# A change to a kernel

A Trainium2 kernel in Tile for eight cores. Each change is traced through the code before it is run; then its result is given, and at the end why.

## The inputs

From the reference program:

~~~python
kernel_name = 'mk_adj_resnorm_d2_adj_r2_7e97f9'
_drawn_inputs = setup_float32
def setup_float32(seed: int=0):
    np.random.seed(seed)
    _w = jnp.asarray
    def _rec_inputs():
        import jax
        import jax.numpy as jnp
        _gk = jax.random.key(0)
        x = -0.000929 + 1 * jax.random.normal(jax.random.fold_in(_gk, 1), (8192, 64), jnp.float32)
        _w = (1.0 + jnp.arange(8192, dtype=jnp.float32)) ** (-0.5)
        _w = _w / _w.mean()
        _pij = jnp.clip(0.000244141 * _w[:, None] * _w[None, :], 0.0, 1.0)
        _a = jax.random.uniform(jax.random.fold_in(_gk, 2), (8192, 8192)) < _pij
        _af = _a.astype(jnp.float32)
        adj = _af
        return (x, adj)
    x, adj = _rec_inputs()
    def _L0_gnn_setup():
        import jax, jax.numpy as jnp
        import numpy as np
        N, D_IN, D_OUT = (8192, 64, 64)
        AVG_DEG = 32.0
        L2_EPS = 1e-12
        key = jax.random.key(0)
        kx, ka, kw, kb = jax.random.split(key, 4)
        X = jax.random.normal(kx, (N, D_IN), dtype=jnp.float32)
        adj = (jax.random.uniform(ka, (N, N)) < AVG_DEG / N).astype(jnp.float32)
        bound = 1.0 / np.sqrt(2 * D_IN)
        W = jax.random.uniform(kw, (2 * D_IN, D_OUT), dtype=jnp.float32, minval=-bound, maxval=bound)
        b = jax.random.uniform(kb, (D_OUT,), dtype=jnp.float32, minval=-bound, maxval=bound)
        return {'X': X, 'adj': adj, 'W': W, 'b': b}
    _L0_gnn_all = _L0_gnn_setup()
    _L0_gnn_in = {k: v for k, v in _L0_gnn_all.items() if k in ('W', 'b')}
    del _L0_gnn_all
    def _L1_gnn_setup():
        import jax, jax.numpy as jnp
        import numpy as np
        HOP = 2
        N = 8192
        HIDDEN = 64
        key = jax.random.key(0)
        k1, k2, k3 = jax.random.split(key, 3)
        user_embs = jax.random.normal(k1, (N, HIDDEN), dtype=jnp.float32)
        adj = jax.random.uniform(k2, (N, N), dtype=jnp.float32)
        limit = float(np.sqrt(6.0 / (2 * HIDDEN + HIDDEN)))
        W = jax.random.uniform(k3, (HOP, 2 * HIDDEN, HIDDEN), dtype=jnp.float32, minval=-limit, maxval=limit)
        return {'user_embs': user_embs, 'adj': adj, 'W': W}
    _L1_gnn_all = _L1_gnn_setup()
    _L1_gnn_in = {k: v for k, v in _L1_gnn_all.items() if k in ('W',)}
    del _L1_gnn_all
    return {'x': x, 'adj': adj, 'L0_gnn_W': _L0_gnn_in['W'], 'L0_gnn_b': _L0_gnn_in['b'], 'L1_gnn_W': _L1_gnn_in['W']}
def setup_float32(seed=0):
    import zlib
    import numpy as np
    out = dict(_drawn_inputs(seed))
    spreads = {}
    factors = {}
    for name, (base, spread) in spreads.items():
        noise = np.random.default_rng([zlib.crc32(name.encode()), seed]).standard_normal(out[name].shape)
        drawn = base * np.exp(spread * noise) if base else spread * noise
        out[name] = jnp.asarray(drawn.astype(out[name].dtype))
    for name, factor in factors.items():
        out[name] = (out[name] * factor).astype(out[name].dtype)
    return out
def setup_inputs():
    return {k: jnp.asarray(v).astype(jnp.bfloat16) for k, v in setup_float32(0).items()}
~~~

## The kernel

This version passes the check below.

~~~python
from concourse import mybir
import concourse.bass as bass
from concourse.masks import make_identity
F32 = mybir.dt.float32
BF = mybir.dt.bfloat16
I32 = mybir.dt.int32
ACT = mybir.ActivationFunctionType
OP = mybir.AluOpType
R = 8
C = 4
CH = 256
KT = 64
D = 64
def input_shard_spec():
    shard = ("core_a", "core_b", "hbm")
    return {"adj": (shard, None), "x": (shard, None)}
def kernel(tc, ins, outs):
    nc = tc.nc
    adj, x, out = ins["adj"], ins["x"], outs[0]
    W0, b0, W1 = ins["L0_gnn_W"], ins["L0_gnn_b"], ins["L1_gnn_W"]
    with (
        tc.sbuf_pool(name="big", bufs=1) as big,
        tc.sbuf_pool(name="stage", bufs=3) as stage,
        tc.sbuf_pool(name="wk", bufs=2) as wk,
        tc.psum_pool(name="ps", bufs=1) as ps,
    ):
        xo = big.tile([128, C, 2, D], BF, name="xo")
        nc.sync.dma_start(out=xo[:], in_=x[:, :].rearrange("(c p s) d -> p c (s d)", c=C, s=2))
        x0 = big.tile([128, R, C * 2 * D], BF, name="x0")
        x1r = [big.tile([128, R, 2 * D], BF, name=f"x1r{c}") for c in range(C)]
        x2r = [big.tile([128, R, 2 * D], BF, name=f"x2r{c}") for c in range(C)]
        outr = x1r
        AT = [big.tile([128, KT, CH], BF, name=f"AT{c}") for c in range(C)]
        ident = big.tile([128, 128], BF, name="ident")
        make_identity(nc, ident[:])
        ones = big.tile([128, 32], BF, name="ones")
        nc.vector.memset(ones[:], 1.0)
        sel = big.tile([128, 1], F32, name="sel")
        nc.vector.memset(sel[:], 1.0 / 32.0)
        nhalf = big.tile([128, 2], F32, name="nhalf")
        nc.vector.memset(nhalf[:], -0.5)
        def wagg(src, nm):
            t = big.tile([128, D], BF, name=nm)
            nc.scalar.dma_start(out=t[0:64, :], in_=src)
            nc.scalar.dma_start(out=t[64:128, :], in_=src)
            return t
        def wx(src, nm):
            t = big.tile([128, 2, D], BF, name=nm)
            nc.vector.memset(t[:], 0.0)
            nc.scalar.dma_start(out=t[0:64, 0, :], in_=src)
            nc.scalar.dma_start(out=t[64:128, 1, :], in_=src)
            return t
        w0t, w0b = wx(W0[0:64, :], "w0t"), wx(W0[64:128, :], "w0b")
        w0a = wagg(W0[64:128, :], "w0a")
        w1a = [wagg(W1[k, 0:64, :], f"w1a{k}") for k in range(2)]
        w1x = [wx(W1[k, 64:128, :], f"w1x{k}") for k in range(2)]
        bias = big.tile([128, D], BF, name="bias")
        nc.scalar.dma_start(out=bias[:], in_=b0.partition_broadcast(128) if hasattr(b0, "partition_broadcast") else b0[:].partition_broadcast(128))
        groups = [list(range(8))]
        with tc.collective(
            replica_groups=groups,
            shared_outs=[x0[:], *[t[:] for t in (*x1r, *x2r)]],
            sems=1 + 3 * C,
        ) as cc:
            sems = list(cc.sems)
            def share(dst, src):
                s = sems.pop(0)
                n = cc.remote_dma_broadcast_einops(dst, src, remote_sem=s, repeat="R p f -> S p R f")
                cc.wait_inc(s, n, acquire=[dst])
            share(x0[:], xo[:].rearrange("p c s d -> p (c s d)"))
            def transposed(src, nm, c):
                t = ps.tile([128, 128], BF, name="tp", tag="epi")
                nc.tensor.transpose(t[:], src, ident[:])
                o = big.tile([128, 128], BF, name=f"{nm}{c}")
                nc.vector.tensor_copy(out=o[:], in_=t[:])
                return o
            xT, z0, x1T, x2T = [], [], [None] * C, [None] * C
            x1f = [big.tile([128, 2, D], F32, name=f"x1f{c}") for c in range(C)]
            for c in range(C):
                xT.append(transposed(xo[:, c].rearrange("p s d -> p (s d)"), "xT", c))
                zp = ps.tile([128, 2, D], F32, name="zp", tag="epi")
                for s in range(2):
                    nc.tensor.matmul(zp[:, s, :], lhsT=xT[c][:], rhs=w0t[:, s, :], start=True, stop=True)
                z = big.tile([128, 2, D], F32, name=f"z0{c}")
                nc.vector.tensor_tensor(out=z[:], in0=zp[:], in1=bias[:].unsqueeze(1).broadcast_to([128, 2, D]), op=OP.add)
                z0.append(z)
            def rsqrt(dst, src, add, lo):
                nc.vector.tensor_scalar(out=dst, in0=src, scalar1=add, scalar2=lo, op0=OP.add, op1=OP.max)
                nc.gpsimd.tensor_tensor(out=dst, in0=dst, in1=nhalf[:], op=OP.pow)
            def layernorm(dst, v):
                st = wk.tile([128, 2, 6], F32, name="st")
                mv = wk.tile([128, 2, 2], F32, name="mv")
                for s in range(2):
                    nc.vector.bn_stats(out=st[:, s, :], in_=v[:, s, :])
                    nc.vector.bn_aggr(out=mv[:, s, :], in_=st[:, s, :])
                rs = wk.tile([128, 2], F32, name="rs")
                rsqrt(rs[:], mv[:, :, 1], 1e-5, 0.0)
                for s in range(2):
                    nc.vector.tensor_scalar(
                        out=dst[:, s, :], in0=v[:, s, :], scalar1=mv[:, s, 0:1], scalar2=rs[:, s : s + 1],
                        op0=OP.subtract, op1=OP.mult,
                    )
            def epi0(c, agg):
                aT = wk.tile([128, CH], BF, name="aT")
                nc.scalar.copy(out=aT[:], in_=agg[:, 0, :])
                dT = wk.tile([128, CH], F32, name="dT")
                nc.vector.tensor_copy(out=dT[:], in_=agg[:, 1, :])
                zp = ps.tile([128, 2, D + 2], F32, name="zq", tag="epi")
                for s in range(2):
                    sl = slice(s * 128, (s + 1) * 128)
                    nc.tensor.matmul(zp[:, s, 0:D], lhsT=xT[c][:], rhs=w0b[:, s, :], start=True, stop=False)
                    nc.tensor.matmul(zp[:, s, 0:D], lhsT=aT[:, sl], rhs=w0a[:], start=False, stop=True)
                    nc.tensor.matmul(zp[:, s, D : D + 1], lhsT=dT[:, sl], rhs=sel[:], start=True, stop=True)
                dg = wk.tile([128, 2], F32, name="dg")
                nc.vector.tensor_scalar(out=dg[:], in0=zp[:, :, D], scalar1=1.0, scalar2=1.0, op0=OP.add, op1=OP.max)
                nc.vector.reciprocal(out=dg[:], in_=dg[:])
                z = wk.tile([128, 2, D], F32, name="z")
                for s in range(2):
                    nc.vector.scalar_tensor_tensor(
                        out=z[:, s, :], in0=zp[:, s, 0:D], scalar=dg[:, s : s + 1], in1=z0[c][:, s, :], op0=OP.mult, op1=OP.add
                    )
                rl = wk.tile([128, 2, D], F32, name="rl")
                sq = wk.tile([128, 2, D], F32, name="sq")
                ss = wk.tile([128, 2], F32, name="ss")
                nc.vector.tensor_scalar(out=rl[:], in0=z[:], scalar1=0.0, scalar2=None, op0=OP.max)
                for s in range(2):
                    nc.vector.scalar_tensor_tensor(
                        out=sq[:, s, :], in0=z[:, s, :], scalar=0.0, in1=z[:, s, :], op0=OP.max, op1=OP.mult,
                        accum_out=ss[:, s : s + 1],
                    )
                rsqrt(ss[:], ss[:], 0.0, 1e-24)
                v = wk.tile([128, 2, D], F32, name="v")
                for s in range(2):
                    nc.vector.scalar_tensor_tensor(
                        out=v[:, s, :], in0=rl[:, s, :], scalar=ss[:, s : s + 1], in1=xo[:, c, s, :], op0=OP.mult, op1=OP.add
                    )
                layernorm(x1f[c], v)
                xb = big.tile([128, 2 * D], BF, name=f"x1b{c}")
                nc.scalar.copy(out=xb[:], in_=x1f[c][:].rearrange("p s d -> p (s d)"))
                share(x1r[c][:], xb[:])
                x1T[c] = transposed(xb[:], "x1T", c)
            for c in range(C):
                agg = ps.tile([128, 2, CH], F32, name="agg")
                for h in range(2):
                    aa = []
                    for b in range(2):
                        a = stage.tile([128, 4096], BF, name="a")
                        for q in range(4):
                            r0 = CH * c + 128 * (q % 2) + 64 * b + q // 2
                            nc.sync.dma_start(
                                out=a[32 * q : 32 * q + 32, :],
                                in_=adj[r0 : r0 + 63 : 2, 4096 * h : 4096 * h + 4096],
                            )
                        aa.append(a)
                    for g2 in range(2):
                        tq = [ps.tile([128, 2, 16, 64], BF, name=f"tq{k}") for k in range(2)]
                        kt0 = (h * 2 + g2) * 16
                        for k in range(16):
                            kt = kt0 + k - h * 32
                            col = (kt // 2) * 256 + kt % 2
                            for b in range(2):
                                for q in range(4):
                                    nc.tensor.transpose(
                                        tq[q // 2][:, q % 2, k, b * 32 : b * 32 + 32],
                                        aa[b][32 * q : 32 * q + 32, col : col + 255 : 2],
                                        ident[32 * q : 32 * q + 32, 32 * q : 32 * q + 32],
                                    )
                        for k in range(2):
                            o = AT[c][:, kt0 : kt0 + 16, :].bitcast(I32).rearrange("p k (q w) -> p q k w", q=4)[:, 2 * k : 2 * k + 2]
                            i = tq[k][:].bitcast(I32)
                            if k == 0:
                                nc.vector.tensor_copy(out=o, in_=i)
                            else:
                                nc.scalar.copy(out=o, in_=i)
                        for kt in range(kt0, kt0 + 16):
                            r, j = kt // 8, kt % 8
                            hp = (kt % 2) * 64
                            nc.tensor.matmul(
                                agg[hp : hp + 64, 0, :], lhsT=x0[:, r, j * D : (j + 1) * D], rhs=AT[c][:, kt, :],
                                start=kt < 2, stop=kt >= KT - 2, skip_group_check=True,
                            )
                        for kt in range(kt0, kt0 + 16):
                            qp = (kt % 4) * 32
                            nc.tensor.matmul(
                                agg[qp : qp + 32, 1, :], lhsT=ones[:], rhs=AT[c][:, kt, :],
                                start=False, stop=kt >= KT - 4, skip_group_check=True,
                            )
                epi0(c, agg)
            def hop(k, xr, tags):
                acc = [ps.tile([128, 2, CH], F32, name=f"acc{k}{j}", tag=tags[j]) for j in range(2)]
                for cp in range(C):
                    for c in range(C):
                        for r in range(R):
                            for s in range(2):
                                hp = s * 64
                                nc.tensor.matmul(
                                    acc[c // 2][hp : hp + 64, c % 2, :],
                                    lhsT=xr[cp][:, r, s * D : (s + 1) * D],
                                    rhs=AT[c][:, r * 8 + cp * 2 + s, :],
                                    start=(c % 2 == 0 and cp == 0 and r == 0), stop=(cp == C - 1 and r == R - 1),
                                    skip_group_check=True,
                                )
                return acc
            def zed(c, k, acc, xTc):
                aT = wk.tile([128, CH], BF, name="aT")
                nc.vector.tensor_copy(out=aT[:], in_=acc[c // 2][:, c % 2, :])
                zp = ps.tile([128, 2, D], F32, name="zp", tag="epi")
                for s in range(2):
                    sl = slice(s * 128, (s + 1) * 128)
                    nc.tensor.matmul(zp[:, s, :], lhsT=xTc[:], rhs=w1x[k][:, s, :], start=True, stop=False)
                    nc.tensor.matmul(zp[:, s, :], lhsT=aT[:, sl], rhs=w1a[k][:], start=False, stop=True)
                return zp
            acc = hop(0, x1r, ["acc0", "acc1"])
            for c in range(C):
                zp = zed(c, 0, acc, x1T[c])
                xb = big.tile([128, 2 * D], BF, name=f"x2b{c}")
                nc.scalar.activation(out=xb[:], in_=zp[:].rearrange("p s d -> p (s d)"), func=ACT.Tanh)
                share(x2r[c][:], xb[:])
                x2T[c] = transposed(xb[:], "x2T", c)
            acc = hop(1, x2r, ["tq0", "tq1"])
            for c in range(C):
                zp = zed(c, 1, acc, x2T[c])
                x3 = wk.tile([128, 2, D], F32, name="x3")
                nc.scalar.activation(out=x3[:], in_=zp[:], func=ACT.Tanh)
                v = wk.tile([128, 2, D], F32, name="v")
                nc.vector.tensor_tensor(out=v[:], in0=x3[:], in1=x1f[c][:], op=OP.add)
                ob = big.tile([128, 2, D], BF, name=f"ob{c}")
                layernorm(ob, v)
                share(outr[c][:], ob[:].rearrange("p s d -> p (s d)"))
                nc.sync.dma_start(
                    out=out[:, :].rearrange("(r c p s) d -> c p r (s d)", r=R, c=C, s=2)[c], in_=outr[c][:]
                )
~~~

## The check

Each version is built for the chip and then run in the instruction-level simulator with its race detector on. The run must end, and the outputs must be finite and agree with the reference within bounds. A version can fail by a data race, a semaphore race, a deadlock, NaN or inf, wrong values, a read of memory that it has not written, or a refusal by the build. The simulator fills memory that was never written with NaN and refuses most reads of bytes that still belong to an earlier tile. Tile gives a tile its slot at its first write; tiles of one tag take their slots in the order in which the code first writes them, while other ready work may be reordered; a deadlock over slots is found when the kernel is built.

## Change 1, to the kernel above

~~~diff
--- before.py
+++ after.py
@@ -20,15 +20,17 @@
     W0, b0, W1 = ins["L0_gnn_W"], ins["L0_gnn_b"], ins["L1_gnn_W"]
     with (
         tc.sbuf_pool(name="big", bufs=1) as big,
-        tc.sbuf_pool(name="stage", bufs=3) as stage,
+        tc.sbuf_pool(name="stage", bufs=4) as stage,
         tc.sbuf_pool(name="wk", bufs=2) as wk,
         tc.psum_pool(name="ps", bufs=1) as ps,
     ):
         xo = big.tile([128, C, 2, D], BF, name="xo")
         nc.sync.dma_start(out=xo[:], in_=x[:, :].rearrange("(c p s) d -> p c (s d)", c=C, s=2))
         x0 = big.tile([128, R, C * 2 * D], BF, name="x0")
-        x1r = [big.tile([128, R, 2 * D], BF, name=f"x1r{c}") for c in range(C)]
-        x2r = [big.tile([128, R, 2 * D], BF, name=f"x2r{c}") for c in range(C)]
+        x1b_ = big.tile([128, C, R, 2 * D], BF, name="x1r")
+        x1r = [x1b_[:, c] for c in range(C)]
+        x2b_ = x0[:].rearrange("p r f -> p (r f)").rearrange("p (c r f) -> p c r f", c=C, r=R)
+        x2r = [x2b_[:, c] for c in range(C)]
         outr = x1r
         AT = [big.tile([128, KT, CH], BF, name=f"AT{c}") for c in range(C)]
         ident = big.tile([128, 128], BF, name="ident")
@@ -59,7 +61,7 @@
         groups = [list(range(8))]
         with tc.collective(
             replica_groups=groups,
-            shared_outs=[x0[:], *[t[:] for t in (*x1r, *x2r)]],
+            shared_outs=[x0[:], x1b_[:]],
             sems=1 + 3 * C,
         ) as cc:
             sems = list(cc.sems)
@@ -74,7 +76,7 @@
                 o = big.tile([128, 128], BF, name=f"{nm}{c}")
                 nc.vector.tensor_copy(out=o[:], in_=t[:])
                 return o
-            xT, z0, x1T, x2T = [], [], [None] * C, [None] * C
+            xT, z0, x1T, x2T, x1b = [], [], [None] * C, [None] * C, [None] * C
             x1f = [big.tile([128, 2, D], F32, name=f"x1f{c}") for c in range(C)]
             for c in range(C):
                 xT.append(transposed(xo[:, c].rearrange("p s d -> p (s d)"), "xT", c))
@@ -100,11 +102,13 @@
                         out=dst[:, s, :], in0=v[:, s, :], scalar1=mv[:, s, 0:1], scalar2=rs[:, s : s + 1],
                         op0=OP.subtract, op1=OP.mult,
                     )
-            def epi0(c, agg):
+            def epi0_evict(agg):
                 aT = wk.tile([128, CH], BF, name="aT")
                 nc.scalar.copy(out=aT[:], in_=agg[:, 0, :])
                 dT = wk.tile([128, CH], F32, name="dT")
                 nc.vector.tensor_copy(out=dT[:], in_=agg[:, 1, :])
+                return aT, dT
+            def epi0(c, aT, dT):
                 zp = ps.tile([128, 2, D + 2], F32, name="zq", tag="epi")
                 for s in range(2):
                     sl = slice(s * 128, (s + 1) * 128)
@@ -137,70 +141,74 @@
                 layernorm(x1f[c], v)
                 xb = big.tile([128, 2 * D], BF, name=f"x1b{c}")
                 nc.scalar.copy(out=xb[:], in_=x1f[c][:].rearrange("p s d -> p (s d)"))
-                share(x1r[c][:], xb[:])
-                x1T[c] = transposed(xb[:], "x1T", c)
-            for c in range(C):
-                agg = ps.tile([128, 2, CH], F32, name="agg")
-                for h in range(2):
-                    aa = []
-                    for b in range(2):
-                        a = stage.tile([128, 4096], BF, name="a")
-                        for q in range(4):
-                            r0 = CH * c + 128 * (q % 2) + 64 * b + q // 2
-                            nc.sync.dma_start(
-                                out=a[32 * q : 32 * q + 32, :],
-                                in_=adj[r0 : r0 + 63 : 2, 4096 * h : 4096 * h + 4096],
+                share(x1r[c], xb[:])
+                x1b[c] = xb
+            def load(g):
+                c, h = g // 4, g % 4
+                a = stage.tile([128, 2, 2048], BF, name="a")
+                for b in range(2):
+                    for q in range(4):
+                        r0 = CH * c + 128 * (q % 2) + 64 * b + q // 2
+                        nc.sync.dma_start(
+                            out=a[32 * q : 32 * q + 32, b, :],
+                            in_=adj[r0 : r0 + 63 : 2, 2048 * h : 2048 * h + 2048],
+                        )
+                return a
+            def turn(g, a):
+                c, kt0 = g // 4, (g % 4) * 16
+                for k2 in range(2):
+                    tq = [ps.tile([128, 2, 8, 64], BF, name=f"tq{k}{k2}") for k in range(2)]
+                    for k in range(8):
+                        kk = k2 * 8 + k
+                        col = (kk // 2) * 256 + kk % 2
+                        for b in range(2):
+                            for q in range(4):
+                                nc.tensor.transpose(
+                                    tq[q // 2][:, q % 2, k, b * 32 : b * 32 + 32],
+                                    a[32 * q : 32 * q + 32, b, col : col + 255 : 2],
+                                    ident[32 * q : 32 * q + 32, 32 * q : 32 * q + 32],
+                                )
+                    k0 = kt0 + k2 * 8
+                    for k in range(2):
+                        o = AT[c][:, k0 : k0 + 8, :].bitcast(I32).rearrange("p k (q w) -> p q k w", q=4)[:, 2 * k : 2 * k + 2]
+                        i = tq[k][:].bitcast(I32)
+                        if k == 0:
+                            nc.vector.tensor_copy(out=o, in_=i)
+                        else:
+                            nc.scalar.copy(out=o, in_=i)
+            def gather0(g, agg):
+                c, kt0 = g // 4, (g % 4) * 16
+                for kt in range(kt0, kt0 + 16):
+                    r, j = kt // 8, kt % 8
+                    hp = (kt % 2) * 64
+                    nc.tensor.matmul(
+                        agg[hp : hp + 64, 0, :], lhsT=x0[:, r, j * D : (j + 1) * D], rhs=AT[c][:, kt, :],
+                        start=kt < 2, stop=kt >= KT - 2, skip_group_check=True,
+                    )
+                for kt in range(kt0, kt0 + 16):
+                    qp = (kt % 4) * 32
+                    nc.tensor.matmul(
+                        agg[qp : qp + 32, 1, :], lhsT=ones[:], rhs=AT[c][:, kt, :],
+                        start=False, stop=kt >= KT - 4, skip_group_check=True,
+                    )
+            class Hop:
+                def __init__(self, k, xr, tags):
+                    self.acc = [ps.tile([128, 2, CH], F32, name=f"acc{k}{j}", tag=tags[j]) for j in range(2)]
+                    self.xr, self.seen = xr, []
+                def piece(self, cp, c):
+                    first = c // 2 not in [s // 2 for s in self.seen]
+                    self.seen.append(c)
+                    last = self.seen.count(c) == C
+                    for r in range(R):
+                        for s in range(2):
+                            hp = s * 64
+                            nc.tensor.matmul(
+                                self.acc[c // 2][hp : hp + 64, c % 2, :],
+                                lhsT=self.xr[cp][:, r, s * D : (s + 1) * D],
+                                rhs=AT[c][:, r * 8 + cp * 2 + s, :],
+                                start=first and r == 0, stop=last and r == R - 1,
+                                skip_group_check=True,
                             )
-                        aa.append(a)
-                    for g2 in range(2):
-                        tq = [ps.tile([128, 2, 16, 64], BF, name=f"tq{k}") for k in range(2)]
-                        kt0 = (h * 2 + g2) * 16
-                        for k in range(16):
-                            kt = kt0 + k - h * 32
-                            col = (kt // 2) * 256 + kt % 2
-                            for b in range(2):
-                                for q in range(4):
-                                    nc.tensor.transpose(
-                                        tq[q // 2][:, q % 2, k, b * 32 : b * 32 + 32],
-                                        aa[b][32 * q : 32 * q + 32, col : col + 255 : 2],
-                                        ident[32 * q : 32 * q + 32, 32 * q : 32 * q + 32],
-                                    )
-                        for k in range(2):
-                            o = AT[c][:, kt0 : kt0 + 16, :].bitcast(I32).rearrange("p k (q w) -> p q k w", q=4)[:, 2 * k : 2 * k + 2]
-                            i = tq[k][:].bitcast(I32)
-                            if k == 0:
-                                nc.vector.tensor_copy(out=o, in_=i)
-                            else:
-                                nc.scalar.copy(out=o, in_=i)
-                        for kt in range(kt0, kt0 + 16):
-                            r, j = kt // 8, kt % 8
-                            hp = (kt % 2) * 64
-                            nc.tensor.matmul(
-                                agg[hp : hp + 64, 0, :], lhsT=x0[:, r, j * D : (j + 1) * D], rhs=AT[c][:, kt, :],
-                                start=kt < 2, stop=kt >= KT - 2, skip_group_check=True,
-                            )
-                        for kt in range(kt0, kt0 + 16):
-                            qp = (kt % 4) * 32
-                            nc.tensor.matmul(
-                                agg[qp : qp + 32, 1, :], lhsT=ones[:], rhs=AT[c][:, kt, :],
-                                start=False, stop=kt >= KT - 4, skip_group_check=True,
-                            )
-                epi0(c, agg)
-            def hop(k, xr, tags):
-                acc = [ps.tile([128, 2, CH], F32, name=f"acc{k}{j}", tag=tags[j]) for j in range(2)]
-                for cp in range(C):
-                    for c in range(C):
-                        for r in range(R):
-                            for s in range(2):
-                                hp = s * 64
-                                nc.tensor.matmul(
-                                    acc[c // 2][hp : hp + 64, c % 2, :],
-                                    lhsT=xr[cp][:, r, s * D : (s + 1) * D],
-                                    rhs=AT[c][:, r * 8 + cp * 2 + s, :],
-                                    start=(c % 2 == 0 and cp == 0 and r == 0), stop=(cp == C - 1 and r == R - 1),
-                                    skip_group_check=True,
-                                )
-                return acc
             def zed(c, k, acc, xTc):
                 aT = wk.tile([128, CH], BF, name="aT")
                 nc.vector.tensor_copy(out=aT[:], in_=acc[c // 2][:, c % 2, :])
@@ -210,23 +218,66 @@
                     nc.tensor.matmul(zp[:, s, :], lhsT=xTc[:], rhs=w1x[k][:, s, :], start=True, stop=False)
                     nc.tensor.matmul(zp[:, s, :], lhsT=aT[:, sl], rhs=w1a[k][:], start=False, stop=True)
                 return zp
-            acc = hop(0, x1r, ["acc0", "acc1"])
-            for c in range(C):
-                zp = zed(c, 0, acc, x1T[c])
-                xb = big.tile([128, 2 * D], BF, name=f"x2b{c}")
-                nc.scalar.activation(out=xb[:], in_=zp[:].rearrange("p s d -> p (s d)"), func=ACT.Tanh)
-                share(x2r[c][:], xb[:])
-                x2T[c] = transposed(xb[:], "x2T", c)
-            acc = hop(1, x2r, ["tq0", "tq1"])
-            for c in range(C):
-                zp = zed(c, 1, acc, x2T[c])
-                x3 = wk.tile([128, 2, D], F32, name="x3")
-                nc.scalar.activation(out=x3[:], in_=zp[:], func=ACT.Tanh)
-                v = wk.tile([128, 2, D], F32, name="v")
-                nc.vector.tensor_tensor(out=v[:], in0=x3[:], in1=x1f[c][:], op=OP.add)
-                ob = big.tile([128, 2, D], BF, name=f"ob{c}")
-                layernorm(ob, v)
-                share(outr[c][:], ob[:].rearrange("p s d -> p (s d)"))
-                nc.sync.dma_start(
-                    out=out[:, :].rearrange("(r c p s) d -> c p r (s d)", r=R, c=C, s=2)[c], in_=outr[c][:]
-                )
+            pieces = {9: [(0, 0)], 10: [(0, 1)], 12: [(1, 0)], 13: [(1, 1)], 14: [(0, 2)], 15: [(1, 2)]}
+            hop1 = Hop(0, x1r, ["acc0", "acc1"])
+            G = 4 * C
+            with tc.manual_schedule(engines={mybir.EngineType.PE}):
+                tiles = {}
+                pend = None
+                for g in range(G + 1):
+                    if g < G:
+                        turn(g, load(g))
+                    if pend is not None:
+                        epi0(*pend)
+                        pend = None
+                    if g > 0:
+                        if (g - 1) % 4 == 0:
+                            agg = ps.tile([128, 2, CH], F32, name="agg")
+                        gather0(g - 1, agg)
+                        for p in pieces.get(g, []):
+                            hop1.piece(*p)
+                        if (g - 1) % 4 == 3:
+                            pend = ((g - 1) // 4, *epi0_evict(agg))
+                for p in [(2, 0), (2, 1)]:
+                    hop1.piece(*p)
+                epi0(*pend)
+                for c in range(C - 1):
+                    x1T[c] = transposed(x1b[c][:], "x1T", c)
+                for p in [(2, 2), (0, 3), (1, 3), (2, 3)]:
+                    hop1.piece(*p)
+                x1T[3] = transposed(x1b[3][:], "x1T", 3)
+                def finish1(c):
+                    zp = zed(c, 0, hop1.acc, x1T[c])
+                    xb = big.tile([128, 2 * D], BF, name=f"x2b{c}")
+                    nc.scalar.activation(out=xb[:], in_=zp[:].rearrange("p s d -> p (s d)"), func=ACT.Tanh)
+                    share(x2r[c], xb[:])
+                    return xb
+                def finish2(c):
+                    zp = zed(c, 1, hop2.acc, x2T[c])
+                    x3 = wk.tile([128, 2, D], F32, name="x3")
+                    nc.scalar.activation(out=x3[:], in_=zp[:], func=ACT.Tanh)
+                    v = wk.tile([128, 2, D], F32, name="v")
+                    nc.vector.tensor_tensor(out=v[:], in0=x3[:], in1=x1f[c][:], op=OP.add)
+                    ob = big.tile([128, 2, D], BF, name=f"ob{c}")
+                    layernorm(ob, v)
+                    share(outr[c], ob[:].rearrange("p s d -> p (s d)"))
+                    nc.sync.dma_start(
+                        out=out[:, :].rearrange("(r c p s) d -> c p r (s d)", r=R, c=C, s=2)[c], in_=outr[c]
+                    )
+                x2b = []
+                for c in range(C):
+                    hop1.piece(3, c)
+                    if c > 0:
+                        x2b.append(finish1(c - 1))
+                x2b.append(finish1(C - 1))
+                for c in range(C):
+                    x2T[c] = transposed(x2b[c][:], "x2T", c)
+                hop2 = Hop(1, x2r, ["tq00", "tq10"])
+                for c in range(C):
+                    hop2.piece(0, c)
+                for c in range(C):
+                    for cp in range(1, C):
+                        hop2.piece(cp, c)
+                    if c > 0:
+                        finish2(c - 1)
+                finish2(C - 1)
~~~

### Trace

**Step 1. The hunks in order.**
- Pools and buffers: `stage` goes from 3 to 4 slots. `x1r` becomes four slices of one tile. `x2r` becomes four slices of a view of `x0`.
- `shared_outs` shrinks to `x0` and `x1b_`. The semaphore count stays 1 + 3·4.
- A list `x1b` is added.
- `epi0` is split: `epi0_evict` copies `agg` out, and `epi0` takes `aT, dT`.
- The `x1T` transposes leave `epi0`.
- `load` fetches a quarter of the columns into `[128, 2, 2048]`. `turn` transposes 8 column tiles at a time into `tq{k}{k2}`, each `[128, 2, 8, 64]` BF. `gather0` holds the old aggregation matmuls.
- `hop` becomes class `Hop` with `piece(cp, c)` and computed start and stop flags.
- The main body is software-pipelined over 16 groups under a manual PE order. `finish1` and `finish2` replace the tail loops, and hop 2 uses tags `tq00` and `tq10`.

**Step 2. Space.** In SBUF, `stage` adds one slot of 2·2048·2 = 8192 B. The four old `x2r` tiles, 8·128·2 = 2048 B each, give back 8192 B, so the net is zero. In PSUM:
- `epi` takes 1 bank (`zq` is 528 B).
- `agg` is 2·256·4 = 2048 B, 1 bank.
- `acc0` and `acc1` take 1 bank each.
- The four `tq` tags are 2·8·64·2 = 2048 B, 1 bank each.

The sum is 8 of 8, and `acc1j` at 2048 B fits the slots of `tq00` and `tq10`.

**Step 3. Does the view of `x0` hold the right shape?** `x0` has 8·512 = 4096 elements per partition, and C·R·128 = 4096. `x2r[c]` is `[128, 8, 128]`, contiguous in the free dimension, with no later dimension that crosses partitions. `x1b_[:, c]` has the same shape.

**Step 4. Can a peer's `x2r` broadcast land in `x0` while `gather0` still reads it here?** A peer runs `share(x2r[0], ...)` after `zed(0, ...)`, which reads `acc0`. That needs `piece(3, 0)`, which reads `x1r[3]`, guarded by `cc.wait_inc(s, n, acquire=[dst])` for all senders. This core sends `x1r[3]` in `epi0(3)`, whose input is the eviction of `agg` after `gather0(15)`, the last read of `x0`. PE matmuls complete in program order, so all earlier reads are done too. The chain closes through `share(x1r[c], xb[:])`.

**Step 5. Can `outr[0]` overwrite `x1r[0]` early?** A peer's `finish2(0)` needs pieces (1..3, 0) of hop 2, hence this core's `x2r[3]`. That is sent by `finish1(3)`, after `piece(3, 3)`, the last hop 1 piece. Ordered by `x2b.append(finish1(C - 1))`.

**Step 6. Are the pieces ready in the manual PE order?** At g=4, `pend` takes c=0, and `epi0(0)` runs at g=5. Piece (0,0) is at g=9 and (0,1) at g=10; AT[1] was filled by `turn(4..7)`. `epi0(1)` is at g=9, before (1,0) at g=12. (0,2) at g=14 uses AT[2] from `turn(8..11)`. `epi0(2)` is at g=13, before the (2,·) pieces after the loop. `epi0(3)` precedes (3,c). Each c collects cp 0, 1, 2, 3 exactly once, so `self.seen.count(c) == C` fires on the fourth. No PE instruction waits for a later one, and `agg` at g=5 needs only the eviction of g=4.

**Step 7. Start flags.** For bank `acc0`, (0,0) has `first` true and r=0 starts both halves, s=0 on partitions 0–63 and s=1 on 64–127. (0,1) finds `0 in [s // 2 ...]`, so it does not start. Its columns 256–511 have clear bits and are overwritten first. For `acc1`, (0,2) starts. In `agg`, kt=0 and kt=1 start before any count matmul. The sums are intact.

**Step 8. Column indices in `turn`.** For kk=15, col = 7·256 + 1 = 1793, and the slice 1793:2048:2 has 128 entries. Global kt = 16h + kk matches 2048·h, since 16 tiles times 128 columns is 2048. The output view with k0 and 8 tiles matches the `tq` shape: `[128, 2, 8, 32]` words on both sides.

**Step 9. Which bank does each transpose write?** The transposes read `a[32 * q : 32 * q + 32, b, ...]` with the identity at the same partitions. The contraction covers 32 partitions starting at 32q, so q selects row tile 32q. The destination is `tq[q // 2][:, q % 2, k, ...]`.

In the old code, `tq` was `[128, 2, 16, 64]` BF. The stride of index `q % 2` was 16·64·2 = 2048 B, exactly a bank. So q=0 and q=1 wrote different banks of `tq0`, q=2 and q=3 different banks of `tq1`, and every row tile had a bank to itself.

In the new code the stride is 8·64·2 = 1024 B. For k2=0, k=0, b=0:
- q=0 (row tile 0) writes bytes 0–63 of the `tq00` bank.
- q=1 (row tile 32) writes bytes 1024–1087 of the same bank.
- q=2 and q=3 (row tiles 64 and 96) share the `tq10` bank.

**Step 10. Does anything order those two writes?** The Trainium skill's PSUM page says different row tiles cannot access one bank at the same time, and that software must synchronise them. It records `PSUM_COLLISION` or wrong sums when they do. Its TensorE page says matmuls on different row groups run concurrently, starting about 4 ns apart. In the code, q=0 and q=1 are consecutive on PE, with no wait for the earlier transpose, data dependency or eviction between them. `tc.manual_schedule` fixes issue order only. Tile leaves two TensorE writes to one bank in queue order, which does not cover different row tiles. Both outputs span all 128 partitions, so the quadrants coincide as well.

The middle trip k=4, b=1 and the last, k=7, b=1, repeat this. All 16 groups do so in both `k2` halves.

**Step 11. Remaining places.** Hop 1 and hop 2 matmuls contract over all 128 partitions, so they are not split into row tiles. `x1T` is filled for c=0..2 and then 3 before `finish1`. `epi0_evict` keeps at most two `aT` live. `x2T` exists before `finish2`. Thirteen shares match 13 semaphores.

**Step 12. Weighing.** The aliasing of `x0`, the riskiest-looking edit, closes through the `x1r[3]` exchange. The halved `tq` tile puts two row tiles into one bank from the first `turn(0)`, with nothing ordering them. This is met on every schedule, before any output. The expected failure is a PSUM bank conflict reported as a race. The remaining doubt is whether the detector models row-tile concurrency.

Verdict before the run: it fails with a data race (chance of passing: 13 in 100).

### Result

The version failed with a data race.

~~~text
concourse.bass_interp.WorkerRaceCondition: Worker process crashed during simulation: 1 (exit code 1), 2 (exit code 1), 3 (exit code 1), 4 (exit code 1), 5 (exit code 1), 6 (exit code 1), 8 (exit code 1)
Worker 1 raised bass_rust.PsumBankConflict: PSUM bank conflict (core 0): PE WRITE(tq00_210) and the earlier PE WRITE(tq00_210) both use PSUM bank 3, partitions 0-31, and nothing orders them: the earlier instruction is PE instruction #4 and engine PE is only synchronized with PE instructions through #0. PSUM collision: two Tensor Engine matmuls from different row tiles (stationary operands at SBUF partitions 0 and 32, tiling mode 32x128) write the same PSUM bank quadrant (partitions 0-127 and 0-127) without ordering. The PE array runs different row tiles of one tiling mode concurrently; on trn2 [cut]
Prior Instruction I-212 :  PE Matmult out=[dt.bfloat16@tq00_210_set:[[1024, 128], [1, 32]]] in=[dt.bfloat16@ident_114_set:[[128, 32], [1, 32]], dt.bfloat16@a_201_set:[[4096, 32], [2, 128]]] start_tensor_calc=True stop_tensor_calc=True is_transpose=True tile_size=(32, 128) tile_position=(0, 0) ldweights=False  layer=timed_kernel
Current Instruction I-213 :  PE Matmult out=[dt.bfloat16@tq00_210_set+512:[[1024, 128], [1, 32]]] in=[dt.bfloat16@ident_114_set+4128:[[128, 32], [1, 32]], dt.bfloat16@a_201_set+131072:[[4096, 32], [2, 128]]] start_tensor_calc=True stop_tensor_calc=True is_transpose=True tile_size=(32, 128) tile_position=(32, 0) ldweights=False  layer=timed_kernel
Prior Instruction Traceback:
File "kernel.py", line 229, in kernel
turn(g, load(g))
File "kernel.py", line 166, in turn
nc.tensor.transpose(
~~~

## Trying a fix

Steps 9 and 10 found this fault. Instructions I-212 and I-213 are the q=0 and q=1 transposes, row tiles (0, 0) and (32, 0). Offset 512 elements is 1024 B, inside bank 3 of `tq00`. The `[128, 2, 8, 64]` shape must again give every q a bank; the message is cut after "on trn2".

~~~diff
--- before.py
+++ after.py
@@ -157,24 +157,21 @@
             def turn(g, a):
                 c, kt0 = g // 4, (g % 4) * 16
-                for k2 in range(2):
-                    tq = [ps.tile([128, 2, 8, 64], BF, name=f"tq{k}{k2}") for k in range(2)]
-                    for k in range(8):
-                        kk = k2 * 8 + k
-                        col = (kk // 2) * 256 + kk % 2
-                        for b in range(2):
-                            for q in range(4):
-                                nc.tensor.transpose(
-                                    tq[q // 2][:, q % 2, k, b * 32 : b * 32 + 32],
-                                    a[32 * q : 32 * q + 32, b, col : col + 255 : 2],
-                                    ident[32 * q : 32 * q + 32, 32 * q : 32 * q + 32],
-                                )
-                    k0 = kt0 + k2 * 8
-                    for k in range(2):
-                        o = AT[c][:, k0 : k0 + 8, :].bitcast(I32).rearrange("p k (q w) -> p q k w", q=4)[:, 2 * k : 2 * k + 2]
-                        i = tq[k][:].bitcast(I32)
-                        if k == 0:
-                            nc.vector.tensor_copy(out=o, in_=i)
-                        else:
-                            nc.scalar.copy(out=o, in_=i)
+                tq = [ps.tile([128, 2, 16, 64], BF, name=f"tq{k}") for k in range(2)]
+                for k in range(16):
+                    col = (k // 2) * 256 + k % 2
+                    for b in range(2):
+                        for q in range(4):
+                            nc.tensor.transpose(
+                                tq[q // 2][:, q % 2, k, b * 32 : b * 32 + 32],
+                                a[32 * q : 32 * q + 32, b, col : col + 255 : 2],
+                                ident[32 * q : 32 * q + 32, 32 * q : 32 * q + 32],
+                            )
+                for k in range(2):
+                    o = AT[c][:, kt0 : kt0 + 16, :].bitcast(I32).rearrange("p k (q w) -> p q k w", q=4)[:, 2 * k : 2 * k + 2]
+                    i = tq[k][:].bitcast(I32)
+                    if k == 0:
+                        nc.vector.tensor_copy(out=o, in_=i)
+                    else:
+                        nc.scalar.copy(out=o, in_=i)
             def gather0(g, agg):
                 c, kt0 = g // 4, (g % 4) * 16
@@ -273,5 +270,5 @@
                 for c in range(C):
                     x2T[c] = transposed(x2b[c][:], "x2T", c)
-                hop2 = Hop(1, x2r, ["tq00", "tq10"])
+                hop2 = Hop(1, x2r, ["tq0", "tq1"])
                 for c in range(C):
                     hop2.piece(0, c)
~~~

The stride of `q % 2` is 16·64·2 = 2048 B, so the four row tiles write four banks. Two tags of two banks plus `epi`, `agg`, `acc0` and `acc1` still total 8, and hop 2 fits the renamed tags. Each `turn` now waits for both copies of the previous one, which need no later PE instruction. The remaining risk is a fault that the early stop hid, above all in the reuse of `x0` for `x2r`; the exchange of `x1r[3]` appears to order it. Chance of passing: 84 in 100.

The patched version passed the check.

The pass confirms that one bank for each row tile cures the fault; the patched version was not run on a chip. It adds no ordering between the row tiles, but gives up the `k2` halves: each `turn` fills both `tq` tiles, so the next one waits for both copies, where the change had a second pair of tiles. Grouped loads, deferred epilogues, hop pieces and the reuse of `x0` stay. The two hunks were run only together.

## Why change 1 failed

The deciding rule comes from the Trainium skill's PSUM page and from the message: different row tiles may not write one bank at the same time, and software must order them. PE queue order does not do so.

In the passing kernel the 16 in the shape of `tq` protected the same destination line, because it made the step of `q % 2` a whole bank. A chip would likely be harmed: the page records error 1004 or wrong sums for matmul writes of this kind, though this kernel was not run on one.

The trace in hindsight. Steps 9 and 10 decided it and hold. The result settles the doubt in Step 12 about whether the detector models row-tile concurrency: it does. The closures in Steps 4 to 8 on the reuse of `x0`, the piece order, the start flags and the columns are supported by the pass of the patched version, since it keeps those lines or their arithmetic, except the 8-tile output view of Step 8, which the patch replaces by one of 16; a simulator pass settles nothing about a chip.

To carry over. When a change shrinks or reshapes a PSUM tile that matmuls or transposes from different row tiles write, recompute the byte step between their outputs: row tiles of one tiling mode that write the same 32-partition quadrants each need their own 2 KiB bank unless something orders the writes.
